# A change to a kernel

A Trainium2 kernel in Tile. Each change is traced through the code before it is run; then its result is given, and at the end why.

## The inputs

The reference program's inputs, by name, type and shape:

~~~text
x: float32 [32, 64, 1024]
itok_B_0_15: int32 [32]
itok_B_3_7: int32 [32]
L0_cond_weights: float32 [16, 64, 64]
L0_ffn_weight: float32 [1024, 1024]
L0_ffn_lora_A: float32 [8, 1024, 16]
L0_ffn_lora_B: float32 [8, 16, 1024]
L0_ffn_gw1: float32 [32, 1024]
L0_ffn_gb1: float32 [32]
L0_ffn_ln_gamma: float32 [32]
L0_ffn_ln_beta: float32 [32]
L0_ffn_gw2: float32 [8, 32]
L0_ffn_gb2: float32 [8]
L1_cond_weight: float32 [8, 1024, 1024]
L1_ffn_w_gate: float32 [2752, 1024]
L1_ffn_w_up: float32 [2752, 1024]
L1_ffn_w_down: float32 [1024, 2752]
~~~

## The kernel

This version passes the check below. Parts that the changes do not touch are left out, as marked.

~~~python
from contextlib import ExitStack
import numpy as np
import concourse.bass as bass
import concourse.tile as tile
from concourse import mybir
from concourse.bass import ds
from concourse._compat import with_exitstack
F32 = mybir.dt.float32
F16 = mybir.dt.float16
F8 = mybir.dt.float8e4
I32 = mybir.dt.int32
AF = mybir.ActivationFunctionType
ALU = mybir.AluOpType
AX = mybir.AxisListType
PSUM = bass.MemoryType.PSUM
DRAM = bass.MemoryType.DRAM
B, S, D = 32, 64, 1024
N = B * S
P = 128
KB = D // P
TB = 512
NTB = N // TB
# ... lines 23 to 25 left out
NL = 8
SLOTS = 17
E0, EN = 3, 5
I = 2752
NBLK = I // P
NJ = NBLK // 2
EPS = 1e-5
XS = 64.0
WS = 1024.0
DS = 1.0 / WS
# ... lines 36 to 58 left out
):
    nc = tc.nc
    V, A, G, T, SY = nc.vector, nc.scalar, nc.gpsimd, nc.tensor, nc.sync
    const = ctx.enter_context(tc.tile_pool(name="const", bufs=1))
    big = ctx.enter_context(tc.tile_pool(name="big", bufs=8))
    stp = ctx.enter_context(tc.tile_pool(name="stp", bufs=4))
    dram = ctx.enter_context(tc.tile_pool(name="dram", bufs=1, space=DRAM))
    x1d = dram.tile([KB // 2, NTB, P, 2, TB], F32, name="x1d")
    y1d = [dram.tile([SLOTS * P + N, w], F16, name=f"y1d{i}") for i, w in enumerate((1024, 512, 512))]
    y1e = dram.tile([SLOTS * P + TB, 512], F16, name="y1e")
# ... lines 69 to 72 left out
    sle_i = const.tile([1, 2, SLOTS], I32, name="sle_i")
    wru_i = const.tile([1, B], I32, name="wru_i")
    pru_i = const.tile([1, B], I32, name="pru_i")
    rare_i = const.tile([1, 1], I32, name="rare_i")
    ones32 = const.tile([P, P], F32, name="ones32")
    V.memset(ones32, 1.0)
    NACC = 44
    acc = const.tile([P, 3, NACC], F32, name="acc")
    V.memset(acc, 0.0)
    thr = const.tile([P, 8], F32, name="thr")
    wmp = ExitStack()
# ... lines 84 to 86 left out
    def split(hi, lo, src, scale, hi_eng=None, lo_eng=None):
        A.activation(hi, src, AF.Copy, scale=scale)
        (lo_eng or V).scalar_tensor_tensor(lo, src, scale, hi, ALU.mult, ALU.subtract)
    pvals = {}
    def pos_val(eng, b):
        if (eng, b) not in pvals:
            src, top = (pru_i, SLOTS * P + b * S) if eng is SY else (pos_i, min(b * P + S, SLOTS * P - S))
# ... lines 94 to 96 left out
    psB = ctx.enter_context(tc.tile_pool(name="psB", bufs=8, space=PSUM))
    l0 = ExitStack()
# ... lines 99 to 105 left out
    tabf = stp.tile([P, 16, S], F32, tag="st", name="tabf")
# ... lines 107 to 129 left out
    def router(t0, nt):
# ... lines 131 to 150 left out
        A.activation(var, var, AF.Sqrt, bias=epst, scale=1.0 / GH)
# ... lines 152 to 176 left out
        def top(src, o):
# ... lines 178 to 198 left out
        tb = q // 4
        y = y0[tb]
        cols = slice((q % 4) * P, (q % 4) * P + P)
        pg = psB.tile([P, 2, 160], F32, tag="ps", name=f"pg{q}")
# ... lines 203 to 208 left out
    def slot_table():
# ... lines 210 to 223 left out
        eq, m1, m2 = t("eq"), t("m1"), t("m2")
# ... lines 225 to 233 left out
        for _ in range(4):
            yield
        rkp = psB.tile([P, B], F32, tag="ps", name="rkp")[0:B]
# ... lines 237 to 269 left out
        for _ in range(4):
            yield
        sp = psB.tile([P, 2 * B + SLOTS], F32, tag="ps", name="sp")
        sep, sop, sfp = sp[0:B, 0:B], sp[0:B, B : 2 * B], sp[0:B, 2 * B :]
        for d, v in ((sep, m1), (sop, m3), (sfp, m4)):
            T.matmul(d, ones32[0:B, 0:B], v, start=True, stop=True)
            yield
        r = slice(0, 1)
        pf, so, rare, mx, sf = (t(nm, n)[r] for nm, n in (("pf", B), ("so", B), ("rare", 1), ("mx", 1), ("sf", SLOTS)))
        V.tensor_tensor(so, sop[r], half[r, 0:B], ALU.mult)
        yield
        V.tensor_tensor(pf, sep[r], ev[r, 0:B], ALU.mult)
# ... lines 282 to 284 left out
        V.scalar_tensor_tensor(pf, pf, 2.0, half[r, 0:B], ALU.mult, ALU.add)
        yield
        V.tensor_scalar(pf, pf, float(S), float(SLOTS * P - S), ALU.mult, ALU.min)
# ... lines 288 to 290 left out
        V.tensor_reduce(rare, ev[r, 0:B], AX.X, ALU.add)
        yield
        V.tensor_scalar(rare, rare, float(SLOTS), None, ALU.is_gt)
        yield
        V.tensor_scalar(so, idr[r], float(E0), None, ALU.is_lt)
        yield
        V.tensor_reduce(mx, so, AX.X, ALU.max)
# ... lines 298 to 300 left out
        V.tensor_copy(rare_i, rare)
        yield
        V.tensor_tensor(so, bat, pf, ALU.subtract)
        yield
        V.scalar_tensor_tensor(pf, so, rare, pf, ALU.mult, ALU.add)
        yield
        V.tensor_copy(pru_i, pf)
        yield
        V.tensor_scalar(wru_i, idr[r], 256.0, None, ALU.mult)
        yield
        V.tensor_scalar(sf, sfp[r], 256.0, -256.0 * E0, ALU.mult, ALU.add)
        yield
        V.tensor_scalar(sle_i[:, 0, :], sf, 0.0, None, ALU.max)
# ... lines 314 to 344 stand in the diff
            T.transpose(pt[:, t, :], tmp[:, tb * 4 + t, 0:128], eyes)
        sl_ = slice(tb * TB, tb * TB + TB)
        pf_ = pt.rearrange("p a b -> p (a b)")
        split(tws[:, 0, sl_], tws[:, 1, sl_], pf_, 1.0)
    wpool = wmp.enter_context(tc.tile_pool(name="wpool", bufs=2, side="right"))
    xtp = wmp.enter_context(tc.tile_pool(name="xtp", bufs=2, side="right"))
    wm = {}
    def load_wm(op):
        wm[op] = wpool.tile([P, 2, KB, 256], F16, tag="wm", name=f"wm{op}")
        for k in (0, 4):
            wf = stp.tile([P, 4, 256], F32, tag="st", name=f"wf{op}_{k}")
            SY.dma_start(wf, wmain[op, :, k : k + 4])
            yield
            split(wm[op][:, 0, k : k + 4], wm[op][:, 1, k : k + 4], wf, WS)
            yield
    def main_steps(op, o, tb):
        ps = psB.tile([P, TB], F32, tag="ps", name=f"ps{op}_{o}_{tb}")
        oc = slice(o * P, o * P + P)
        first = True
        for wh, yh in ((0, 0), (1, 0), (0, 1)):
            for k in range(KB):
                T.matmul(ps, wm[op][:, wh, k, oc], y0[tb][yh][:, k, :], start=first, stop=False)
                first = False
                yield ps
    def main_mm(op, o, tb):
        for ps in main_steps(op, o, tb):
            pass
        return ps
    def lora_mm(ps, op, o, tb):
        oc = slice(op * 256 + o * P, op * 256 + o * P + P)
        tk = slice(tb * TB, tb * TB + TB)
# ... lines 376 to 391 stand in the diff
                eng.tensor_copy(xsl[op][:, :, :, ds(pv, S)], hl[:, :, :, j * S : j * S + S])
    bb = nc.cur_bb.bb.instructions
    seen = [len(bb)]
    last_of = {}
    def strict():
        for ins in bb[seen[0] :]:
            e = ins.engine
            if e in (T.engine, V.engine, A.engine, G.engine, SY.engine):
                if e in last_of:
                    tc.add_manual_dep(
                        ins,
                        last_of[e],
                        mybir.DependencyInfo(mybir.DependencyClass.NoSync, mybir.DependencyReason.DATA),
                        reason="strict",
# ... lines 406 to 411 stand in the diff
                tc.add_manual_dep(
                    ins,
                    last_of[ins.engine],
                    mybir.DependencyInfo(mybir.DependencyClass.NoSync, mybir.DependencyReason.DATA),
                    reason="behind",
                )
    NQ = B // 2
    xf, xh, routers, tables = {}, {}, [], []
    POOL_LO = (8, 10, 12, 14)
    def fetch(q):
        if q < NQ:
            xf[q] = l0s.tile([P, D], F32, tag="xf", name=f"xf{q}", bufs=4)
            SY.dma_start(xf[q], x[q])
    def slack():
        for gen in (routers, tables, routers):
            if gen:
                run(gen[0])
    def split_x(q):
        if q >= NQ:
            return
        h = xh[q] = l0s.tile([P, 2, D], F16, tag="xh", name=f"xh{q}")
        A.activation(h[:, 0, :], xf[q], AF.Copy, scale=XS)
        if q in POOL_LO:
            G.tensor_tensor(xf[q], xf[q], c64.to_broadcast([P, D]), ALU.mult)
            G.tensor_tensor(h[:, 1, :], xf[q], h[:, 0, :], ALU.subtract)
        else:
            V.scalar_tensor_tensor(h[:, 1, :], xf[q], XS, h[:, 0, :], ALU.mult, ALU.subtract)
    def mix(q):
        tb = q // 4
        if q % 4 == 0:
            y0[tb] = [big.tile([P, KB, TB], F16, tag="big", name=f"y0_{tb}_{i}") for i in range(2)]
        y, h = y0[tb], xh[q]
        cols = slice((q % 4) * P, (q % 4) * P + P)
        for g in range(2):
            pc = psB.tile([P, 4, P], F32, tag="ps", name=f"pc{q}_{g}")
            for t in range(4):
                tt = slice((g * 4 + t) * P, (g * 4 + t) * P + P)
                T.matmul(pc[:, t, :], h[:, 0, tt], blk[:, q, 0, :], start=True, stop=False)
                T.matmul(pc[:, t, :], h[:, 0, tt], blk[:, q, 1, :], start=False, stop=False)
                T.matmul(pc[:, t, :], h[:, 1, tt], blk[:, q, 0, :], start=False, stop=True)
            split(y[0][:, g * 4 : g * 4 + 4, cols], y[1][:, g * 4 : g * 4 + 4, cols], pc, DS)
# ... lines 453 to 459 stand in the diff
    def ahead_steps():
        for u in order[:LA]:
            for n, ps in enumerate(main_steps(*u)):
                if n == 0:
                    ahead.append((ps, u))
                yield
    fill = ahead_steps()
    def run(gen, n=1):
        for _ in range(n):
            next(gen, None)
    A.activation(p1[:, 0:1], epst, AF.Sqrt)
    SY.dma_start(tabf, w0)
    SY.dma_start(crow, cond)
# ... lines 473 to 475 left out
    split(tab[:, :, 0, :], tab[:, :, 1, :], tabf, WS)
    for q in range(NQ):
        for h in range(2):
            b = 2 * q + h
            cv = G.value_load(crow[0:1, b : b + 1], min_val=0, max_val=15 * P)
            pr = slice(h * S, h * S + S)
            G.tensor_copy(
                blk[pr, q, :, h * S : h * S + S], tabw[pr, ds(cv, P)].rearrange("p (h d) -> p h d", h=2)
            )
    SY.dma_start(agf, ag)
# ... lines 486 to 488 left out
    split(ags[:, :, 0, :], ags[:, :, 1, :], agf, WS)
    SY.dma_start(gv, gvec.to_broadcast([P, gv.shape[1]]))
    wm0 = load_wm(0)
    ai = 0
    for q in range(NQ):
        fetch(q + 3)
        if q == 1:
            SY.dma_start(eyes, eye)
            run(wm0)
            tables.append(slot_table())
            run(tables[0])
        if q in (5, 9, 13):
            for r_ in routers:
                run(r_, 99)
            routers[:] = [router(q - 5, 4)]
        split_x(q + 2)
        slack()
        mix(q)
        if q >= 6:
            run(fill, 6)
        if q:
            down(q - 1)
# ... lines 511 to 517 stand in the diff
            lbf = stp.tile([P, D], F32, tag="st", name="lbf")
            SY.dma_start(lbf, lb)
        if q == 11:
            split(lbs[:, 0, :], lbs[:, 1, :], lbf, LBS)
    run(tables[0], 99)
    run(fill, 9)
    down(NQ - 1)
    run(routers[0], 99)
    lastr = router(NQ - 4, 4)
    run(lastr, 8)
    A.activation(p1[:, 0:1], epst, AF.Exp)
    run(lastr, 99)
    for _ in range(6):
        abs_step(ai)
        ai += 1
    run(fill, 58)
    cn = l0g.tile([P, 2, NE], F32, name="cn")
    V.tensor_reduce(cn[:, 0, :], oh1.rearrange("p t e -> p e t"), AX.X, ALU.add)
    V.tensor_reduce(cn[:, 1, :], oh2.rearrange("p t e -> p e t"), AX.X, ALU.add)
    cp = psB.tile([P, 2 * NE], F32, tag="ps", name="cp")
    T.matmul(cp, ones32, cn.rearrange("p k e -> p (k e)"), start=True, stop=True)
    A.activation(p2, p2, AF.Exp)
    V.tensor_scalar(p1, p2, 1.0, None, ALU.add)
    V.reciprocal(p1, p1)
    V.tensor_tensor(p2, p2, p1, ALU.mult)
    for _ in range(4):
        abs_step(ai)
        ai += 1
    run(fill, 10)
# ... lines 547 to 550 left out
    for o, p_, k in ((oh1, p1, 0), (oh2, p2, 1)):
        V.tensor_tensor(o, o, c3(p_), ALU.mult)
        V.tensor_tensor(o, o, b3(al[:, k, :]), ALU.mult)
    V.tensor_tensor(oh1, oh1, oh2, ALU.add)
    for tb in range(NTB):
        tv = tmp[:, tb * 4 : tb * 4 + 4, 0:128].rearrange("p t (e r) -> p t e r", r=R)
        V.tensor_tensor(
            tv, tv, oh1[:, tb * 4 : tb * 4 + 4, :].unsqueeze(3).to_broadcast([P, 4, NE, R]), ALU.mult
        )
    for tb in range(NTB):
        tw_block(tb)
        if tb == 0:
            run(fill, LA * 24)
# ... lines 564 to 635 stand in the diff
        return q
# ... lines 637 to 671 stand in the diff
        bound(qtail[:, h * 4 : h * 4 + 4], s_.bitcast(I32))
    yt = {}
    def load_y1(tb, part, js):
        k0, k1, src = ((0, 8, y1d[0]), None, (0, 4, y1d[1]), (4, 8, y1d[2] if tb else y1e))[part]
        key = (tb, part // 2)
        if key not in yt:
            yt[key] = (big if tb % 2 else big2).tile([P, KB, TB], F16, tag="big", name=f"yt{tb}_{part // 2}")
# ... lines 679 to 692 stand in the diff
                    z[:, 2 * r : 2 * r + 2].rearrange("p a b -> p (a b)"),
                    y[:, c * 4 + k, :], y[:, c * 4 + 2 + k, :], ALU.add,
                )
            V.tensor_tensor(z[:, 4:6], z[:, 1:4:2], z[:, 0:3:2], ALU.subtract)
            (V if tb == 0 else G).tensor_tensor(
                z[:, 6:8], z[:, 3:4].to_broadcast([P, 2, HT]), z[:, 1:5:3], ALU.subtract
            )
            V.tensor_tensor(z[:, 5], z[:, 4], z[:, 5], ALU.subtract)
            t = tt[(tb, c)]
            A.activation(t[:, k, 0], z[:, 4:8], AF.Copy)
            V.tensor_tensor(t[:, k, 1], z[:, 4:8], t[:, k, 0], ALU.subtract)
# ... lines 704 to 747 stand in the diff
                wf = wk[(c, k)].rearrange("p h e o -> p (h e o)")
                for j in range(gn):
                    s = g0 + j
                    xs = xsl[k // 2][:, :, k % 2, s * P : s * P + P]
                    for i, (xi, wi) in enumerate(((0, 0), (0, 1), (1, 0))):
                        T.matmul(
# ... lines 754 to 765 stand in the diff
            for yd_, c_ in ((yd, c0),) + (((y1e, 0),) if c == 3 and g0 < 8 else ()):
                G.dma_start(
# ... lines 768 to 787 stand in the diff
    xrp = ctx.enter_context(tc.tile_pool(name="xrp", bufs=2))
    ORDER = (1, 2, 5, 6, 7, 3, 4)
    PROD = {
        1: (A11, "B11"), 6: (S2, "T2"), 2: (A12, "B21"), 5: (S1, "T1"), 7: (S3, "T3"), 3: (S4, "B22"), 4: (A22, "T4"),
    }
    TI = {"T1": 0, "T4": 1, "T3": 2, "T2": 3}
    QI = {"B11": 0, "B21": 1, "B22": 2, "T1": 3, "T4": 4, "T3": 5, "T2": 6}
    qd, qpl = {}, {}
    for tb in range(NTB):
        def bsrc(which, kb, hl):
            c, k = kb // 2, kb % 2
            if which[0] == "T":
                return tt[(tb, c)][:, k, hl, TI[which], :]
            r, n = int(which[1]) - 1, int(which[2]) - 1
            return yt[(tb, r)][:, c * 4 + hl * 2 + k, n * HT : n * HT + HT]
# ... lines 803 to 813 stand in the diff
            nm = lambda j: f"qd{op}_{j}"
            qpl[op] = plp.tile([P, 4, P], F8, tag="qpl", name=f"qpl_{op}", bufs=3)
            for j in (A21, A11, A12, A22, S1, S2, S3, S4):
                q[j] = qdp.tile([P, NJ, P], F8, tag="qd", name=nm(j))
            qd[op] = q
            for n, d in ((0, q[A11]), (1, q[A12]), (3, q[A22]), (2, q[A21])):
                for h in range(2):
                    s_ = stp.tile([P, 5, P], F32, tag="st", name=f"ds{op}_{n}_{h}")
                    SY.dma_start(s_, wq[op, :, n * NJ + h * 5 : n * NJ + h * 5 + 5, :])
                    tc.keep_in_program_order(bound(d[:, h * 5 : h * 5 + 5], quotient(s_, 2)))
                    yield
            s_ = stp.tile([P, 4, P], F32, tag="st", name=f"ds{op}_p")
            SY.dma_start(s_, wq[op, :, 4 * NJ :, :])
            bound(qpl[op], quotient(s_, 2))
# ... lines 828 to 837 stand in the diff
            for j in (A11, A12, A22, S1, S2, S3, S4):
                tc.keep_in_program_order(SY.dma_start(qdd[op * 7 + j], qd[op][j].rearrange("p a b -> p (a b)")))
        def load_d(op):
            nm = lambda j: f"qe{tb}_{op}_{j}"
            qpl[op] = plp.tile([P, 4, P], F8, tag="qpl", name=f"qpe{tb}_{op}", bufs=3)
            SY.dma_start(qpl[op].rearrange("p a b -> p (a b)"), qpd[op])
            qd[op] = [None] * 7
            for j in (A11, A12, A22, S1, S2, S3, S4):
                qd[op][j] = qdp.tile([P, NJ, P], F8, tag="qd", name=nm(j))
                SY.dma_start(qd[op][j].rearrange("p a b -> p (a b)"), qdd[op * 7 + j])
        def quant_down():
# ... lines 849 to 854 left out
        groups = [(2 * j, 2 * j + 1) for j in range(NJ)] + [(NBLK - 1,)]
        ywork = [(p_, j) for p_ in (0, 2, 3) for j in range(TB // S)] if tb + 1 < NTB else []
# ... lines 857 to 859 left out
        for gi, g in enumerate(groups):
            if gi + 1 < len(groups):
                for i in groups[gi + 1]:
                    get_q(i)
            for p_, j in ywork[:3]:
                with tc.issue_after(sp_last[0].ins):
                    load_y1(tb + 1, p_, (j,))
            ywork = ywork[3:]
            nb = len(g)
            z = big.tile([P, 8, HT], F32, tag="big", name=f"z{tb}_{gi}")
# ... lines 870 to 873 left out
            for pi in ORDER:
                qi, which = PROD[pi]
                pk = new_ps(f"g{gi}_{pi}")
                for b, i in enumerate(g):
                    for kb in range(4):
                        for hl in range(2):
                            T.matmul(
                                pk[:, b, :], qg[i][:, qi, kb * P : kb * P + P], bsrc(which, kb, hl),
# ... lines 882 to 884 left out
                if pi == 1:
                    A.activation(za, pk, AF.Copy)
                elif pi == 2:
                    V.tensor_tensor(zd, pk, za, ALU.add)
                elif pi == 5:
                    A.activation(zc, pk, AF.Copy)
                elif pi == 6:
                    V.tensor_tensor(za, pk, za, ALU.add)
                    G.tensor_tensor(zb, za, zc, ALU.add)
                elif pi == 7:
                    V.tensor_tensor(za, pk, za, ALU.add)
                    G.tensor_tensor(zc, za, zc, ALU.add)
                elif pi == 3:
                    V.tensor_tensor(zb, pk, zb, ALU.add)
                    G.tensor_tensor(zb, zb, zc, ALU.mult)
# ... lines 900 to 903 left out
                if pi == 6 and pend:
                    pend.pop()()
            if nb == 2:
                qt = (big if gi >= 8 else inp).tile(
                    [P, 2, 7, HT], F16, tag="big" if gi >= 8 else "in", name=f"in{tb}_{gi}"
                )
                quads.append(qt)
                def finish_pair(z=z, qt=qt, za=za, zb=zb):
                    V.tensor_tensor(z[:, 4:6], zb, za, ALU.subtract)
                    (V if tb == 0 else G).tensor_tensor(z[:, 6:8], z[:, 3:4].to_broadcast([P, 2, HT]), z[:, 0:5:4], ALU.subtract)
                    V.tensor_tensor(z[:, 5], z[:, 4], z[:, 5], ALU.subtract)
                    tc.keep_in_program_order(A.activation(qt[:, 0], z[:, 1:8], AF.Copy, scale=gsc))
                    tc.keep_in_program_order(
                        V.scalar_tensor_tensor(qt[:, 1], z[:, 1:8], gsc, qt[:, 0], ALU.mult, ALU.subtract)
                    )
                pend.append(finish_pair)
            else:
# ... lines 921 to 926 stand in the diff
            for hl in range(2):
                T.matmul(
                    pt, qtail[:, k, :], yt[(tb, k // 4)][:, (k // 2 % 2) * 4 + hl * 2 + k % 2, :],
                    start=(k == 0 and hl == 0), stop=(k == KB - 1 and hl == 1),
                )
        gt_ = xrp.tile([P, TB], F32, tag="gt", name=f"gt{tb}", bufs=1)
        A.activation(gt_[:64], pt[:64], AF.Copy)
        V.tensor_tensor(gt_[:64], pt[64:128], gt_[:64], ALU.mult)
        A.activation(tail[:64], gt_[:64], AF.Copy, scale=gsc[:64])
        V.scalar_tensor_tensor(tail[64:128], gt_[:64], gsc[:64], tail[:64], ALU.mult, ALU.subtract)
        if tb:
            load_d(0)
        for op in range(4):
            if op + 1 < 4:
                load_d(op + 1)
            xr = xrp.tile([P, 2, 2, HT], F32, tag="xr", name=f"xr{tb}_{op}")
            SY.dma_start(xr.rearrange("p r n t -> p r (n t)"), x1d[op, tb])
            z = big.tile([P, 8, HT], F32, tag="big", name=f"zd{tb}_{op}")
            def plain(dst, r, n, start):
                cols = slice(n * HT, n * HT + HT)
                for i, (w_, m_) in enumerate(((2 * r, last[:, 0, n]), (2 * r, last[:, 1, n]), (2 * r + 1, tail[:, cols]))):
                    T.matmul(dst, qpl[op][:, w_, :], m_, start=(start and i == 0), stop=(i == 2))
            def put(dst, pk):
                V.scalar_tensor_tensor(dst, pk, fsc, dst, ALU.mult, ALU.add)
            z1, z5, zu = z[:, 0], z[:, 1:2], z[:, 2:3]
            for pi in ORDER:
                qi, which = PROD[pi]
                pk = new_ps(f"d{op}_{pi}")[:, 0]
                rn = {3: (0, 1), 4: (1, 0)}.get(pi)
                for j in range(NJ):
                    for hl in range(2):
                        T.matmul(
                            pk, qd[op][qi][:, j, :], quads[j][:, hl, QI[which], :],
                            start=(j == 0 and hl == 0), stop=(rn is None and j == NJ - 1 and hl == 1),
# ... lines 961 to 963 left out
                if pi == 1:
                    A.activation(z1, pk, AF.Copy, scale=fsc)
                    G.tensor_tensor(xr[:, 0, 0], xr[:, 0, 0], z1, ALU.add)
                elif pi == 6:
# ... lines 968 to 985 left out
            if tb + 1 < NTB:
                if op in (1, 2):
                    combos(tb + 1, op - 1)
                if op == 3:
                    for i in groups[0]:
                        qg[i] = qsp.tile([P, 8, 512], F8, tag="qs", name=f"qh{tb + 1}_{i}")
                        SY.dma_start(qg[i][:, 0:7].rearrange("p a b -> p (a b)"), qgd[i])
def kernel(**inputs):
# ... lines 994 to 998 left out
    xt = x.reshape(N, D).T.reshape(4, 2, P, NTB, TB).transpose(0, 3, 2, 1, 4)
# ... lines 1000 to 1007 left out
    w1 = a["L1_cond_weight"].reshape(NL, 4, 256, KB, P).transpose(1, 3, 4, 0, 2)
# ... lines 1009 to 1016 left out
    wq = np.concatenate(
# ... lines 1018 to 1044 left out
        nc.dram_tensor(k, v.shape, mybir.dt.from_np(v.dtype), kind="ExternalInput").ap() for k, v in arrs.items()
# ... lines 1046 to 1052 left out
~~~

## The check

Each version is built for the chip and then run in the instruction-level simulator with its race detector on. The run must end, and the outputs must be finite and agree with the reference within bounds. A version can fail by a data race, a semaphore race, a deadlock, NaN or inf, wrong values, a read of memory that it has not written, or a refusal by the build. The simulator fills memory that was never written with NaN and refuses most reads of bytes that still belong to an earlier tile. Tile gives a tile its slot at its first write; tiles of one tag take their slots in the order in which the code first writes them, while other ready work may be reordered; a deadlock over slots is found when the kernel is built.

## Change 1, to the kernel above

~~~diff
--- before.py
+++ after.py
@@ -314,31 +314,35 @@
         yield
         V.tensor_scalar(sle_i[:, 1, :], sf, 0.0, 256.0 * EN, ALU.max, ALU.add)
         yield
-    def abs_step(i):
+    def abs_load(i):
         if i < 2 * NBLK:
             s_ = stp.tile([P, 4, 256], F32, tag="st", name=f"ab{i}")
             SY.dma_start(s_, gu[i // 2, :, (i % 2) * 4 : (i % 2) * 4 + 4])
-            for m in range(2):
-                v = s_[:, :, m * P : m * P + P]
-                A.activation(v, v, AF.Abs, accum_out=acc[:, m, i : i + 1])
         elif i == 2 * NBLK:
             s_ = stp.tile([P, KB, P], F32, tag="st", name=f"ab{i}")
             SY.dma_start(s_, gut)
+        else:
+            op, h = divmod(i - 2 * NBLK - 1, 6)
+            n = 8 if h < 5 else 4
+            s_ = stp.tile([P, n, P], F32, tag="st", name=f"ab{i}")
+            SY.dma_start(s_, wq[op, :, h * 8 : h * 8 + n, :])
+        return s_
+    def abs_work(i, s_):
+        def add(v, m, n, top=P):
+            A.activation(v, v, AF.Abs, accum_out=acc[0:top, m, n : n + 1])
+        if i <= 2 * NBLK:
+            w = P if i < 2 * NBLK else 64
             for m in range(2):
-                v = s_[:, :, m * 64 : m * 64 + 64]
-                A.activation(v, v, AF.Abs, accum_out=acc[:, m, i : i + 1])
-        elif i < 2 * NBLK + 25:
-            op, h = divmod(i - 2 * NBLK - 1, 6)
-            s_ = stp.tile([P, 8, P], F32, tag="st", name=f"ab{i}")
-            if h < 5:
-                SY.dma_start(s_, wq[op, :, h * 8 : h * 8 + 8, :])
-                A.activation(s_, s_, AF.Abs, accum_out=acc[:, 2, op * 5 + h : op * 5 + h + 1])
-            else:
-                SY.dma_start(s_[:, 0:4, :], wq[op, :, 40:44, :])
-                v = s_[:, 0:4:2, :]
-                A.activation(v, v, AF.Abs, accum_out=acc[:, 2, 20 + op : 21 + op])
-                v = s_[0:64, 1:4:2, :]
-                A.activation(v, v, AF.Abs, accum_out=acc[0:64, 2, 24 + op : 25 + op])
+                add(s_[:, :, m * w : m * w + w], m, i)
+            return
+        op, h = divmod(i - 2 * NBLK - 1, 6)
+        if h < 5:
+            add(s_, 2, op * 5 + h)
+        else:
+            add(s_[:, 0:4:2, :], 2, 20 + op)
+            add(s_[0:64, 1:4:2, :], 2, 24 + op, 64)
+    def abs_step(i):
+        abs_work(i, abs_load(i))
     def tw_block(tb):
         pt = psB.tile([P, 4, P], F32, tag="ps", name=f"pt{tb}")
         for t in range(4):
@@ -376,16 +380,18 @@
         for i, (wh, yh) in enumerate(((0, 0), (1, 0), (0, 1))):
             T.matmul(ps, lbs[:, wh, oc], tws[:, yh, tk], start=False, stop=(i == 2))
     xtiles = {}
+    def load_xt(n):
+        op, o, tb = order[n] if n < len(order) else (0, 1, 0)
+        if o == 0:
+            xtiles[(op, tb)] = xtp.tile([P, 2, TB], F32, tag="xt", name=f"xt{op}_{tb}", bufs=3)
+            SY.dma_start(xtiles[(op, tb)], xt[op, tb])
     def finish(ps, op, o, tb):
-        if o == 0:
-            xtiles[tb] = xtp.tile([P, 2, TB], F32, tag="xt", name=f"xt{op}_{tb}")
-            SY.dma_start(xtiles[tb], xt[op, tb])
-        xx = xtiles[tb]
+        xx = xtiles[(op, tb)]
         V.scalar_tensor_tensor(xx[:, o, :], ps, PS_, xx[:, o, :], ALU.mult, ALU.add)
         if o == 1:
-            G.dma_start(x1d[op, tb], xx)
             hl = xtp.tile([P, 2, 2, TB], F16, tag="hl", name=f"hl{op}_{tb}")
             split(hl[:, 0], hl[:, 1], xx, XS)
+            SY.dma_start(x1d[op, tb], xx)
             eng = V
             for j in range(TB // S):
                 pv = pos_val(eng, tb * (TB // S) + j)
@@ -406,6 +412,11 @@
                     )
                 last_of[e] = ins.name
         seen[0] = len(bb)
+    def start_strict(instrs):
+        nonlocal bb
+        bb = instrs
+        seen[0] = len(bb)
+        last_of.clear()
     def behind():
         for ins in bb[seen[0] :]:
             if ins.engine in last_of and ins.engine != SY.engine:
@@ -453,7 +464,7 @@
             slack()
     order = [(op, o, tb) for op in range(2) for tb in range(NTB) for o in range(2)]
     order += [
-        (op, o, tb) for op, tbs in ((2, (0, 1)), (3, (0, 1)), (3, (2, 3)), (2, (2, 3))) for tb in tbs for o in range(2)
+        (op, o, tb) for op, tbs in ((2,(0,1)),(3,(0,1)),(3,(2,3)),(2,(2,3))) for tb in tbs for o in range(2)
     ]
     LA = 6
     ahead = []
@@ -511,7 +522,7 @@
             slack()
         if q in (2, 3, 4):
             run(wm0)
-        if q >= 6:
+        if q >= 4:
             abs_step(ai)
             ai += 1
         if q == 9:
@@ -564,72 +575,24 @@
     wm1 = load_wm(1)
     run(wm1, 4)
     strict()
-    def scales():
-        sm = const.tile([P, 3], F32, name="sm")
-        V.tensor_reduce(sm, acc, AX.X, ALU.add)
-        tp = psB.tile([P, 3], F32, tag="ps", name="tp")
-        T.matmul(tp, ones32, sm, start=True, stop=True)
-        V.tensor_scalar(thr[:, 5:8], tp, 1.0 / (I * D), None, ALU.mult)
-        V.tensor_scalar(nin, thr[:, 5:8], EPS, -1.0, ALU.add, ALU.mult)
-        V.reciprocal(nin, nin)
-        V.tensor_tensor(gsc, thr[:, 5:6], thr[:, 6:7], ALU.mult)
-        V.tensor_scalar(gsc, gsc, 1.0 / XS, None, ALU.mult)
-        V.tensor_scalar(fsc, thr[:, 7:8], -1.0 / XS, None, ALU.mult)
     nin = const.tile([P, 3], F32, name="nin")
     gsc = const.tile([P, 1], F32, name="gsc")
     fsc = const.tile([P, 1], F32, name="fsc")
-    wk = {}
-    def load_w1(c, k):
-        pool, tag = (
-            (wkx, "wkx") if (c, k) in ((0, 6), (0, 7), (2, 0), (2, 1))
-            else (big2 if (c, k) in ((1, 0), (1, 1), (2, 2), (2, 3)) else big, "big")
-        )
-        t = pool.tile([P, 2, EN, 256], F16, tag=tag, name=f"wk{c}_{k}")
-        wk[(c, k)] = t
-        for e, n in ((0, 3), (3, EN - 3)):
-            s_ = stp.tile([P, n, 256], F32, tag="st", name=f"w1s{c}_{k}_{e}")
-            SY.dma_start(s_, w1[c, k, :, E0 + e : E0 + e + n])
-            split(t[:, 0, e : e + n], t[:, 1, e : e + n], s_, WS)
-    l0.close()
-    xslp = ExitStack()
-    xpool = xslp.enter_context(tc.tile_pool(name="xslp", bufs=1))
-    wkx = xslp.enter_context(tc.tile_pool(name="wkx", bufs=2))
-    xsl = []
-    for op in range(4):
-        t = xpool.tile([P, 2, 2, SLOTS * P], F16, name=f"xsl{op}")
-        G.memset(t.rearrange("p a b c -> p (a b c)").bitcast(F32), 0.0)
-        xsl.append(t)
-    for ps, u in ahead:
-        lora_mm(ps, *u)
-        finish(ps, *u)
-    es = []
-    for n_, u in enumerate(order[LA:]):
-        op, o, tb = u
-        if (op, o) == (1, 0) and tb in (0, 3):
-            run(load_wm(2 + tb // 3), 4)
-        ps = main_mm(*u)
-        lora_mm(ps, *u)
-        finish(ps, *u)
-        if n_ == 0:
-            rare_v = nc.values_load(rare_i[0:1, 0:1], min_val=0, max_val=1)
-        for _ in range(4):
-            abs_step(ai)
-            ai += 1
-        if n_ < SLOTS:
-            es.append([
-                T.value_load(sle_i[0:1, h, n_ : n_ + 1], min_val=h * EN * 256, max_val=(h * EN + EN - 1) * 256)
-                for h in range(2)
-            ])
-    KS = (0, 1, 2, 3, 6, 7, 4, 5)
-    for k in KS:
-        load_w1(0, k)
-    behind()
-    wmp.close()
-    YD = ((y1d[0], 0), (y1d[0], 512), (y1d[1], 0), (y1d[2], 0))
-    big2 = ctx.enter_context(tc.tile_pool(name="big2", bufs=2, side="right"))
-    qsp = ctx.enter_context(tc.tile_pool(name="qsp", bufs=4, side="right"))
-    cd = ExitStack()
-    cdp = cd.enter_context(tc.tile_pool(name="cdp", bufs=2, side="right"))
+    def scales(m0, m1):
+        sm = const.tile([P, m1 - m0], F32, name=f"sm{m0}")
+        V.tensor_reduce(sm, acc[:, m0:m1, :], AX.X, ALU.add)
+        yield
+        tp = psB.tile([P, m1 - m0], F32, tag="ps", name=f"tp{m0}")
+        T.matmul(tp, ones32, sm, start=True, stop=True)
+        th, iv = thr[:, m0:m1], nin[:, m0:m1]
+        V.tensor_scalar(th, tp, 1.0 / (I * D), None, ALU.mult)
+        V.tensor_scalar(iv, th, EPS, -1.0, ALU.add, ALU.mult)
+        V.reciprocal(iv, iv)
+        if m0 == 0:
+            V.tensor_tensor(gsc, thr[:, 0:1], thr[:, 1:2], ALU.mult)
+            V.tensor_scalar(gsc, gsc, 1.0 / XS, None, ALU.mult)
+        else:
+            V.tensor_scalar(fsc, thr[:, 2:3], -1.0 / XS, None, ALU.mult)
     def quotient(src, m):
         q = src.bitcast(I32)
         A.activation(q, src, AF.Copy, scale=nin[:, m : m + 1])
@@ -637,35 +600,127 @@
     def bound(dst, q):
         return V.tensor_scalar(dst, q, -1.0, 1.0, ALU.max, ALU.min, saturate=False)
     A11, A12, A22, S1, S2, S3, S4, A21 = range(8)
-    def left_sums(q, only=None):
-        sums = (
-            (S1, A21, A22, ALU.add),
-            (S2, S1, A11, ALU.subtract),
-            (S3, A11, A21, ALU.subtract),
-            (S4, A12, S2, ALU.subtract),
-        )
-        for d, a, b, op in sums if only is None else sums[only : only + 1]:
+    def left_sums(q, which):
+        sums = {
+            S1: (A21, A22, ALU.add),
+            S2: (S1, A11, ALU.subtract),
+            S3: (A11, A21, ALU.subtract),
+            S4: (A12, S2, ALU.subtract),
+        }
+        ins = None
+        for d in which:
+            a, b, op = sums[d]
             ins = G.tensor_tensor(q[d], q[a], q[b], op, saturate=False)
-            if only is not None:
-                tc.keep_in_program_order(ins)
+        return ins
     qg, sp_last = {}, [None]
-    def quant_gu(i, h):
-        if h == 0:
-            qg[i] = qsp.tile([P, 8, 512], F8, tag="qs", name=f"qg{i}")
-        q = qg[i]
+    def quant_load(i, h):
         s_ = stp.tile([P, 4, 256], F32, tag="st", name=f"gs{i}_{h}")
         sp_last[0] = SY.dma_start(s_, gu[i, :, h * 4 : h * 4 + 4])
+        return s_
+    def quant_gu(i, h, pool):
+        quant_work(i, h, pool, quant_load(i, h))
+    def quant_work(i, h, pool, s_):
+        if h == 0:
+            qg[i] = pool.tile([P, 8, 512], F8, tag="qs", name=f"qg{i}")
+        q = qg[i]
         for m in range(2):
             quotient(s_[:, :, m * P : m * P + P], m)
         d = q[:, A12 : A22 + 1] if h else q[:, A11 : A21 + 1 : A21 - A11]
         bound(d.rearrange("p m (k o) -> p k m o", o=P), s_.bitcast(I32).rearrange("p k (m o) -> p k m o", m=2))
-        if h == 1:
-            left_sums([q[:, j] for j in range(8)])
+        if h == 0:
+            left_sums([q[:, j] for j in range(8)], (S3,))
+        else:
+            left_sums([q[:, j] for j in range(8)], (S1, S2, S4))
             G.dma_start(qgd[i], q[:, 0:7].rearrange("p a b -> p (a b)"))
+    wk = {}
+    W1X = {(1, 2), (1, 3), (1, 4), (1, 5), (2, 6), (2, 7), (3, 0), (3, 1)}
+    E2 = ((0, 3), (3, EN - 3))
+    def w1_load(c, k, e):
+        e0, n = E2[e]
+        s_ = stp.tile([P, n, 256], F32, tag="st", name=f"w1s{c}_{k}_{e}")
+        SY.dma_start(s_, w1[c, k, :, E0 + e0 : E0 + e0 + n])
+        return s_
+    def w1_work(c, k, e, s_):
+        if e == 0:
+            pool, tag = (w1x, "w1") if (c, k) in W1X else (big2 if (c, k) in ((1, 0), (1, 1)) else big, "big")
+            t = pool.tile([P, 2, EN, 256], F16, tag=tag, name=f"wk{c}_{k}")
+            wk[(c, k)] = t
+        t, (e0, n) = wk[(c, k)], E2[e]
+        split(t[:, 0, e0 : e0 + n], t[:, 1, e0 : e0 + n], s_, WS)
+    def load_w1(c, k):
+        for e in range(2):
+            w1_work(c, k, e, w1_load(c, k, e))
+    l0.close()
+    xslp = ExitStack()
+    xpool = xslp.enter_context(tc.tile_pool(name="xslp", bufs=1))
+    qmp = ExitStack()
+    qm = qmp.enter_context(tc.tile_pool(name="qm", bufs=2))
+    xsl = []
+    for op in range(4):
+        t = xpool.tile([P, 2, 2, SLOTS * P], F16, name=f"xsl{op}")
+        G.memset(t.rearrange("p a b c -> p (a b c)").bitcast(F32), 0.0)
+        xsl.append(t)
+    for n_ in range(1):
+        load_xt(n_)
+    for n_, (ps, u) in enumerate(ahead):
+        load_xt(n_ + 1)
+        lora_mm(ps, *u)
+        finish(ps, *u)
+    es = []
+    KS = (0, 1, 2, 3, 6, 7, 4, 5)
+    W1AT = (19, 19, 20, 20, 24, 24, 25, 25)
+    NGU, NABS, nquant = 2 * NBLK + 1, 2 * NBLK + 25, 0
+    for n_, u in enumerate(order[LA:]):
+        op, o, tb = u
+        if (op, o) == (1, 0) and tb in (0, 3):
+            run(load_wm(2 + tb // 3), 4)
+        load_xt(n_ + LA + 1)
+        ps = main_mm(*u)
+        lora_mm(ps, *u)
+        finish(ps, *u)
+        if n_ == 0:
+            rare_v = nc.values_load(rare_i[0:1, 0:1], min_val=0, max_val=1)
+        if ai >= NGU:
+            started -= 1
+            if started == 0:
+                run(scales(0, 2), 2)
+        for _ in range(4 if ai < NGU else 1 if n_ < 22 else 0):
+            if ai < NABS:
+                abs_step(ai)
+                ai += 1
+                if ai == NGU:
+                    started = 3
+                    break
+        if ai >= NGU and started <= 0 and n_ < 22:
+            for _ in range(1):
+                quant_gu(*divmod(nquant, 2), qm)
+                nquant += 1
+        for k, at in zip(KS, W1AT):
+            if n_ == at:
+                load_w1(0, k)
+        if n_ < SLOTS:
+            es.append([
+                T.value_load(sle_i[0:1, h, n_ : n_ + 1], min_val=h * EN * 256, max_val=(h * EN + EN - 1) * 256)
+                for h in range(2)
+            ])
+    if nquant % 2:
+        quant_gu(nquant // 2, 1, qm)
+        nquant += 1
+    behind()
+    qmp.close()
+    wmp.close()
+    YD = ((y1d[0], 0), (y1d[0], 512), (y1d[1], 0), (y1d[2], 0))
+    big2 = ctx.enter_context(tc.tile_pool(name="big2", bufs=2, side="right"))
+    qsp = ctx.enter_context(tc.tile_pool(name="qsp", bufs=3, side="right"))
+    cd = ExitStack()
+    cdp = cd.enter_context(tc.tile_pool(name="cdp", bufs=2, side="right"))
+    w1x = cd.enter_context(tc.tile_pool(name="w1x", bufs=4, side="right"))
     qtail = const.tile([P, KB, P], F8, name="qtail")
-    def quant_tail(h):
+    def tail_load(h):
         s_ = stp.tile([P, 4, P], F32, tag="st", name=f"gst{h}")
         SY.dma_start(s_, gut[:, h * 4 : h * 4 + 4])
+        return s_
+    def tail_work(h, s_):
         for m in range(2):
             c_ = slice(m * 64, m * 64 + 64)
             quotient(s_[:, :, c_], m)
@@ -679,14 +734,16 @@
         for j in js:
             rv = pos_val(SY, tb * (TB // S) + j)
             SY.dma_start_transpose(yt[key][:, k0:k1, j * S : j * S + S], src[ds(rv, S), :])
-    tt = {}
+    tt, zy = {}, {}
     def combos(tb, c):
         HT = TB // 2
         if c == 0:
             for c_ in range(2):
                 tt[(tb, c_)] = big.tile([P, 2, 2, 4, HT], F16, tag="big", name=f"tt{tb}_{c_}")
         for k in range(2):
-            z = big.tile([P, 8, HT], F32, tag="big", name=f"zy{tb}_{c}_{k}")
+            if tb or c == 0:
+                zy[k] = big.tile([P, 8, HT], F32, tag="big", name=f"zy{tb}_{c}_{k}")
+            z = zy[k]
             for r in range(2):
                 y = yt[(tb, r)]
                 V.tensor_tensor(
@@ -704,44 +761,64 @@
     def rare_ids():
         pks = [psB.tile([S, 256], F32, tag="ps", name=f"pr{c}") for c in range(4)]
         with tc.If(rare_v > 0):
-            with tc.tile_pool(name="rp", bufs=2, side="right") as rp:
-                for b in range(B):
-                    wv = SY.value_load(wru_i[0:1, b : b + 1], min_val=0, max_val=(NL - 1) * 256)
-                    t0 = b % (TB // S) * S
-                    for k in range(KB):
-                        xr_ = rp.tile([P, S], F32, tag="rx", name=f"rx{b}_{k}")
-                        SY.dma_start(xr_, x1d[k // 2, b // (TB // S), :, k % 2, t0 : t0 + S])
-                        xs = rp.tile([P, 2, S], F16, tag="rh", name=f"rh{b}_{k}")
-                        split(xs[:, 0], xs[:, 1], xr_, XS)
-                        s_ = stp.tile([P, 4, 256], F32, tag="st", name=f"rs{b}_{k}")
-                        SY.dma_start(s_, w1[:, k].rearrange("c p e o -> p c (e o)")[:, :, ds(wv, 256)])
-                        wr = cdp.tile([P, 2, 4, 256], F16, tag="yo", name=f"wr{b}_{k}")
-                        split(wr[:, 0], wr[:, 1], s_, WS)
-                        for c in range(4):
-                            for i, (xi, wi) in enumerate(((0, 0), (0, 1), (1, 0))):
-                                T.matmul(
-                                    pks[c], xs[:, xi, :], wr[:, wi, c], start=(k == 0 and i == 0), stop=(k == KB - 1 and i == 2)
-                                )
+            for b in range(B):
+                wv = SY.value_load(wru_i[0:1, b : b + 1], min_val=0, max_val=(NL - 1) * 256)
+                t0 = b % (TB // S) * S
+                for k in range(KB):
+                    xr_ = stp.tile([P, S], F32, tag="st", name=f"rx{b}_{k}")
+                    SY.dma_start(xr_, x1d[k // 2, b // (TB // S), :, k % 2, t0 : t0 + S])
+                    xs = stp.tile([P, 2, S], F16, tag="st", name=f"rh{b}_{k}")
+                    split(xs[:, 0], xs[:, 1], xr_, XS)
+                    s_ = stp.tile([P, 4, 256], F32, tag="st", name=f"rs{b}_{k}")
+                    SY.dma_start(s_, w1[:, k].rearrange("c p e o -> p c (e o)")[:, :, ds(wv, 256)])
+                    wr = cdp.tile([P, 2, 4, 256], F16, tag="yo", name=f"wr{b}_{k}")
+                    split(wr[:, 0], wr[:, 1], s_, WS)
                     for c in range(4):
-                        yo = rp.tile([S, 2, 256], F16, tag="ro", name=f"ro{c}_{b}")
-                        split(yo[:, 0, :], yo[:, 1, :], pks[c], DS)
-                        yd, c0 = YD[c]
-                        r0 = SLOTS * P + b * S
-                        for yd_, c_ in ((yd, c0),) + (((y1e, 0),) if c == 3 and b < TB // S else ()):
-                            G.dma_start(yd_[r0 : r0 + S, c_ : c_ + 512], yo.rearrange("p h o -> p (h o)"))
-    NC = 4
-    NPRE = tuple(range(NBLK))
-    pre = [lambda h=h: quant_tail(h) for h in range(2)] + [lambda i=i, h=h: quant_gu(i, h) for i in NPRE for h in range(2)]
-    share = {0: (0, 4, 4, 4, 0), 1: (3, 3, 3, 3, 0), 2: (3, 3, 3, 3, 0), 3: (3, 3, 3, 3, 0)}
+                        for i, (xi, wi) in enumerate(((0, 0), (0, 1), (1, 0))):
+                            T.matmul(
+                                pks[c], xs[:, xi, :], wr[:, wi, c], start=(k == 0 and i == 0), stop=(k == KB - 1 and i == 2)
+                            )
+                for c in range(4):
+                    yo = cdp.tile([S, 2, 256], F16, tag="yo", name=f"ro{c}_{b}")
+                    split(yo[:, 0, :], yo[:, 1, :], pks[c], DS)
+                    yd, c0 = YD[c]
+                    r0 = SLOTS * P + b * S
+                    for yd_, c_ in ((yd, c0),) + (((y1e, 0),) if c == 3 and b < TB // S else ()):
+                        G.dma_start(yd_[r0 : r0 + S, c_ : c_ + 512], yo.rearrange("p h o -> p (h o)"))
+    NC, AHEAD = 4, 4
+    SHARE = ((1, 2, 2, 1, 1), (1, 2, 2, 1, 2), (2, 3, 3, 3, 2), (2, 1, 0, 0, 0))
+    DABS = (2, 2, 2, 2)
+    W1GI = (((0, 1), (2, 3), (4, 5), (), (6, 7)), ((0, 1), (2, 3), (4, 5), (), (6, 7)), ((0, 1), (2, 3), (), (), (4, 5, 6, 7)))
+    GROUPS = ((0, 4), (4, 4), (8, 3), (11, 3), (14, 3))
+    items = [("q", (i // 2, i % 2)) for i in range(nquant, 2 * NBLK)] + [("t", (h,)) for h in range(2)]
+    dabs = [("a", (i,)) for i in range(ai, NABS)]
+    loads = {"q": quant_load, "t": tail_load, "a": abs_load, "w": w1_load}
+    works = {"q": lambda i, h, s_: quant_work(i, h, qsp, s_), "t": tail_work, "a": abs_work, "w": w1_work}
+    def take(its, n):
+        r = its[:n]
+        its[:n] = []
+        return r
+    plan = []
+    for c in range(NC):
+        for gi in range(len(GROUPS)):
+            p_ = [("w", (c + 1, k, e)) for k in W1GI[c][gi] for e in range(2)] if c + 1 < NC else []
+            if c or gi:
+                p_ += take(dabs, DABS[c]) + take(items, SHARE[c][gi])
+            plan.append(p_)
+    plan[-1] += dabs + items
+    queue = [it for p_ in plan for it in p_]
+    loaded, done = [], [0]
+    def run_items(its):
+        for kind, v in its:
+            while len(loaded) < min(len(queue), done[0] + AHEAD):
+                kd, v_ = queue[len(loaded)]
+                loaded.append(loads[kd](*v_))
+            works[kind](*v, loaded[done[0]])
+            done[0] += 1
+    fscale = scales(2, 3)
     for c in range(NC):
         yd, c0 = YD[c]
-        if c == 3:
-            load_y1(0, 0, range(TB // S))
-            load_y1(0, 2, range(TB // S))
-        for gi, (g0, gn) in enumerate(((0, 4), (4, 4), (8, 3), (11, 3), (14, 3))):
-            if gi == 4 and c + 1 < NC:
-                for k in range(2, KB):
-                    load_w1(c + 1, k)
+        for gi, (g0, gn) in enumerate(GROUPS):
             pss = [psB.tile([P, 256], F32, tag="ps", name=f"pk{c}_{g0 + j}") for j in range(gn)]
             ks = KS if c == 0 else range(KB)
             for k in ks:
@@ -754,12 +831,13 @@
                             pss[j], xs[:, xi, :], wf[:, ds(es[s][wi], 256)],
                             start=(k == ks[0] and i == 0), stop=(k == ks[-1] and i == 2),
                         )
-            if gi == 0:
-                if c == 0:
-                    rare_ids()
-                if c + 1 < NC:
-                    for k in range(2):
-                        load_w1(c + 1, k)
+            if gi == 0 and c == 0:
+                rare_ids()
+                start_strict(nc.cur_bb.bb.instructions)
+            run_items(plan[c * len(GROUPS) + gi])
+            for part, at in ((0, 16), (2, 16), (3, 17)):
+                if c * len(GROUPS) + gi == at:
+                    load_y1(0, part, range(TB // S))
             yo = cdp.tile([P, 4, 2, 256], F16, tag="yo", name=f"yo{c}_{g0}")
             for j in range(gn):
                 split(yo[:, j, 0, :], yo[:, j, 1, :], pss[j], DS)
@@ -768,20 +846,19 @@
                     yd_[g0 * P : g0 * P + gn * P, c_ : c_ + 512].rearrange("(s p) w -> p s w", p=P),
                     yo[:, 0:gn].rearrange("p s h o -> p s (h o)"),
                 )
-            if c == 0 and gi == 0:
-                scales()
-            for _ in range(share[c][gi]):
-                if pre:
-                    pre.pop(0)()
-            if c == 3 and gi == 1:
-                load_y1(0, 3, range(TB // S))
-    for f in pre:
-        f()
+            if c * len(GROUPS) + gi in (9,10):
+                run(fscale)
+            for c_, at in ((0, 2), (1, 4)):
+                if c == 3 and gi == at:
+                    combos(0, c_)
+    strict()
     cd.close()
     xslp.close()
-    for c in range(2):
-        combos(0, c)
+    for c_, at in ((0, 2), (1, 4)):
+        if at > 4:
+            combos(0, c_)
     HT = TB // 2
+    qsq = ctx.enter_context(tc.tile_pool(name="qsq", bufs=1, side="right"))
     inp = ctx.enter_context(tc.tile_pool(name="inp", bufs=8))
     plp = ctx.enter_context(tc.tile_pool(name="plp", bufs=2))
     qdp = ctx.enter_context(tc.tile_pool(name="qdp", bufs=12))
@@ -803,11 +880,8 @@
         def new_ps(nm):
             return psB.tile([P, 2, HT], F32, tag="ps", name=f"{nm}_{tb}")
         def get_q(i):
-            if tb == 0 and i not in NPRE:
-                for h in range(2):
-                    quant_gu(i, h)
-            else:
-                qg[i] = qsp.tile([P, 8, 512], F8, tag="qs", name=f"qh{tb}_{i}")
+            if True:
+                qg[i] = (qsq if i % 4 == 3 else qsp).tile([P, 8, 512], F8, tag="qs", name=f"qh{tb}_{i}")
                 sp_last[0] = SY.dma_start(qg[i][:, 0:7].rearrange("p a b -> p (a b)"), qgd[i])
         def quant_d(op, prev):
             q = [None] * 8
@@ -828,10 +902,10 @@
             yield
             if prev is not None:
                 put_d(prev)
-            for i in range(4):
+            for i in (S1, S2, S3, S4):
                 for h in range(2):
                     cut = lambda v: v[:, h * 5 : h * 5 + 5]
-                    left_sums([cut(v) for v in q], i)
+                    tc.keep_in_program_order(left_sums([cut(v) for v in q], (i,)))
                     yield
         def put_d(op):
             tc.keep_in_program_order(SY.dma_start(qpd[op], qpl[op].rearrange("p a b -> p (a b)")))
@@ -921,6 +995,8 @@
                 last = plp.tile([P, 2, 2, HT], F16, tag="last", name=f"last{tb}")
                 A.activation(last[:, 0], z[:, 0:2], AF.Copy, scale=gsc)
                 V.scalar_tensor_tensor(last[:, 1], z[:, 0:2], gsc, last[:, 0], ALU.mult, ALU.subtract)
+        if tb == 0:
+            behind()
         tail = plp.tile([P, TB], F16, tag="tail", name=f"tail{tb}")
         pt = psB.tile([P, TB], F32, tag="ps", name=f"pt{tb}")
         for k in range(KB):
~~~

### Trace

1. The hunks, in the diff's order.
- `abs_step` splits into `abs_load` (an `st` tile and a DMA) and `abs_work` (A, columns of `acc`).
- `xt` tiles are prefetched by `load_xt`, `bufs=3`, keyed `(op, tb)`. The `x1d` store moves from G to SY.
- `start_strict` is new. `order` is only reformatted. `abs_step` starts at q=4.
- `scales(m0, m1)` becomes a generator on `thr`, `nin`, `gsc`, `fsc`.
- `left_sums` now takes `which`; `quant_*` and `w1_*` split load from work. Pools `qm` and `w1x` come in and `wkx` goes. Loading of `wk(0,k)` moves into the main loop.
- `qsp` goes from 4 to 3, `qsq` is new, and `rp` is replaced by tags `st` and `yo`.
- The layer-1 loop gets `plan`, `run_items`, early `combos` and a second `strict()`. `get_q`, `quant_d` and a `behind()` change in the tail.

2. Does `abs_load` read the same rows? For i=43..66, `divmod(i - 43, 6)` gives op 0..3, h 0..5. At h=5, n=4 and rows 40..43 are read, as before. Columns written are 0..42 for m=0,1 and 0..27 for m=2, inside NACC=44. An index of 67 would give op=4, but `if ai < NABS` with NABS=42+25=67 stops it. Closed.

3. Counts by hand. The q loop now gives 12 steps (q=4..15), then 6 and 4 follow: ai=22 on the printed lines. In the main loop, n_=0..4 add 4 each (42). At n_=5 ai becomes 43=NGU, `started = 3`, break. `started` is decremented at n_=6, 7 and 8, and never read before it is set, because `ai >= NGU` is tested first. At n_=8 `run(scales(0, 2), 2)` passes the single yield and finishes. `quant_gu` runs for n_=8..21: 14 halves, i=0..6, an even count. ai ends at 43+16=59, so `dabs` holds 59..66.

4. Is `nin` ready before `quotient`? `nin[:, 0:2]` is written at n_=8 in the code before the first `quant_gu`, and `acc[:, 0:2, 0:43]` is filled by then. The new columns `thr[:, 0:3]` replace 5:8 consistently in `gsc` and `fsc`. For m=2, the eight `dabs` items go two at a time into c=0, gi=1..4. `fscale` reduces at flat index 9 and finishes at 10, so `nin[:, 2]` and `fsc` precede the tail. Closed.

5. `xt`: `order` has 32 units. `load_xt(0)`, then 1..6 in the `ahead` loop, then `n_ + LA + 1` = 7 upward; index 32 falls to `(0, 1, 0)`, which loads nothing. Every `(op, tb)` is loaded before `finish` reads it. The store `SY.dma_start(x1d[op, tb], xx)` reads `xx` after the update; Tile orders the later `x1d` reads. Closed.

6. Can `wk(0,k)` take `big` slots held by `y0`? With LA=6, tb 0 last appears at index 21 (n_=15), tb 1 at 23 (n_=17), tb 2 at 29 (n_=23), tb 3 at 31 (n_=25). `W1AT` loads four at 19 and 20, two at 24, two at 25, each after that trip's matmuls. Each pair of freed slots matches. The `W1AT` maximum 25 is also the last n_. Closed.

7. `left_sums`: at h=0 the slice `A11 : A21 + 1 : A21 - A11` is 0:8:7, so A11 and A21 exist and S3 is legal. At h=1 S1 precedes S2 and S2 precedes S4. `qgd` is stored after all. `quant_d` keeps the order S1..S4. At most two `qs` tiles are alive, so `qm` (2) and `qsp` (3) suffice.

8. The second `strict()` pins each engine to code order from after `rare_ids()`; `start_strict` points `bb` at the block after the If. Does any first write wait for an instruction later on an engine it blocks? For `st`: the load of item d+3 is issued before work d, and needs the slot of item d-1, already worked. Four slots, AHEAD=4. None is preloaded across the If, because `run_items` starts after it. Item counts: 28 halves plus 2 tails = 30; SHARE takes 6+8+13+3 = 30. Each plan piece is consumed exactly.

9. `wk` slots under that order. c=1: (1,0),(1,1) in `big2`, (1,2)..(1,5) fill `w1x`, and (1,6),(1,7) go to `big` after the last c=0 matmuls. c=2: (2,0)..(2,5) take the six free `big` slots; (2,6),(2,7) come after the last c=1 matmuls. c=3: (3,0),(3,1) take the two free `w1x` slots, (3,2),(3,3) the slots of (1,6),(1,7), and (3,4)..(3,7) come after the last c=2 matmuls. No wait runs backwards. `big2` is then free for the two `yt` tiles.

10. Hazard: `combos(0, 0)` at c=3, gi=2. `big` holds (3,2)..(3,7), six slots. `zy0` and `tt(0,0)` make eight, and `zy0` stays alive for c=1 through `z = zy[k]`. `zy1` is a ninth first write, on V. Does V deadlock? It waits for a `wk(3,k)` release, which follows the gi=4 matmuls on T. Those need three banks for gi=3 and three for gi=4, six of eight, with gi=2's splits already earlier on A and V. gi=3's splits stand behind `zy1` on V, but T needs none of them. gi=3 and gi=4 have no items. So T finishes, slots free, and V goes on. `tt(0,1)` is first written after gi=4. It stalls without a cycle.

11. Data for `combos`: parts 0 and 2 load at index 16, after c=0..2 stored `y1d[0]` and `y1d[1]`. Part 3 reads `y1e` at index 17, after gi=0 and gi=1 of c=3 stored its rows. All transposes are on SY, one stream; the Trainium skill's DMA page warns of corruption only between different transposing streams. The new PSUM reads stay on V and A. Closed.

12. Inside the If, `rx`, `rh` and `rs` use three of four `st` slots per k, `rx` and `rs` released by the splits and `rh` by the matmuls. `yo` tiles are released by matmuls or stores. `get_q`: tiles 0,1,2 in `qsp`, 3 in `qsq`, repeating; four alive at most. `behind()` in the tail points only to earlier instructions.

13. Space in layer 1, bytes per partition: `big` 65536, `stp` 16384, `xsl` 69632, `big2` 16384, `qsp` 12288, `cdp` 8192, `w1x` 20480: 208896. The Trainium skill's SBUF page gives about 208 KiB usable, leaving about 3,900 for `const`. Printed `const` tiles come to roughly 2.8 KiB, `qtail` 1024, `acc` 528 and `ones32` 512 among them. The old peak, with `wkx` and `rp`, was 205824. The main phase adds 4096 for `xt` and trades 10240 for 8192. Remaining `const` tiles and the l0 pools are left out, so the total cannot be closed; the printed part fits.

14. Forecast: a pass. The riskiest new access is the first write of `zy1` under strict order; gi=3 and gi=4 needing only six of `bufs=8` banks closes it. What stays open is a refusal for space from the left-out tiles.

Verdict before the run: it passes the check (chance of passing: 76 in 100).

### Result

The version passed the check.

## Why change 1 passed

A near version deadlocked:

~~~text
DeadlockException: Deadlock detected!
Tile gs15_1_11966 (needed by I-11967, InstDMACopy from kernel.py::617) is waiting for a slot of tag 'st' of pool 'stp' (bufs=4); all of that tag's slots are held by w1s3_4_0_11856, w1s3_4_1_11860, w1s3_5_0_11869, w1s3_5_1_11961.
Tile wk3_4_11963 (needed by I-11964, InstActivation from kernel.py::88) is waiting for a slot of tag 'big' of pool 'big' (bufs=8); all of that tag's slots are held by wk2_0_11096, wk2_1_11105, wk2_2_11231, wk2_3_11240, wk2_4_11350, wk2_5_11359, wk3_2_11844, wk3_3_11853.
[cut]
~~~

From that version to this one (the hunks that bear on the fault; 10 others are left out):

~~~diff
--- before.py
+++ after.py
@@ -785,7 +787,7 @@
                         G.dma_start(yd_[r0 : r0 + S, c_ : c_ + 512], yo.rearrange("p h o -> p (h o)"))
     NC, AHEAD = 4, 4
-    SHARE = ((1, 2, 2, 1, 1), (1, 2, 2, 1, 2), (1, 2, 2, 1, 2), (1, 1, 1, 0, 0))
+    SHARE = ((1, 2, 2, 1, 1), (1, 2, 2, 1, 2), (2, 3, 3, 3, 2), (2, 1, 0, 0, 0))
     DABS = (2, 2, 2, 2)
-    W1GI = ((0, 1,), (2, 3,), (4, 5,), (6,), (7,))
+    W1GI = (((0, 1), (2, 3), (4, 5), (), (6, 7)), ((0, 1), (2, 3), (4, 5), (), (6, 7)), ((0, 1), (2, 3), (), (), (4, 5, 6, 7)))
     GROUPS = ((0, 4), (4, 4), (8, 3), (11, 3), (14, 3))
     items = [("q", (i // 2, i % 2)) for i in range(nquant, 2 * NBLK)] + [("t", (h,)) for h in range(2)]
@@ -800,9 +802,8 @@
     for c in range(NC):
         for gi in range(len(GROUPS)):
-            p_ = [("w", (c + 1, k, e)) for k in W1GI[gi] for e in range(2)] if c + 1 < NC else []
+            p_ = [("w", (c + 1, k, e)) for k in W1GI[c][gi] for e in range(2)] if c + 1 < NC else []
             if c or gi:
                 p_ += take(dabs, DABS[c]) + take(items, SHARE[c][gi])
             plan.append(p_)
-    print("LEFT", len(dabs), len(items))
     plan[-1] += dabs + items
     queue = [it for p_ in plan for it in p_]
~~~

The version holds because `W1GI[2]` places `(4, 5, 6, 7)` at c=2, gi=4, where `run_items` follows that group's matmuls in the code.

The near version loaded k=4, 5 at gi=2 of c=0, 1 and 2. At c=2, `wk3_4` then needs a ninth `big` slot. The message lists the holders as `wk2_0` to `wk2_5`, `wk3_2` and `wk3_3`, with an `InstActivation` waiting. Each of the six `wk2` tiles is read again by gi=4's matmuls of its own `k`.

In code order that activation stands before gi=2's `split` of `pss`, and `strict()` pins A to that order. So gi=2 keeps three PSUM banks, and gi=3 and gi=4 need three each: nine against `bufs=8`. gi=4 stalls at the first write of its third bank, in its first `k`, so no `wk2` slot is freed. The bank part is likely, since the message is cut. The four `st` holders are the `wk3_4` and `wk3_5` loads, and `gs15_1` is the next item, as `nquant` 14 predicts.

At gi=4 the matmuls wait on no later A or V work, because gi=2 and gi=3 are already split. The rule is the task's slot-at-first-write rule plus the code's strict edges. `zy1` at c=3, gi=2 likewise needs only six banks, because `combos` follows the splits.

On a chip. No chip run of this version is shown, and a pass in the simulator leaves that open.

The trace in hindsight. The forecast was right. Step 9 decided it: "(3,4)..(3,7) come after the last c=2 matmuls" is what the near version broke. Step 10 ran the same bank count for `zy1` and closed it; step 14 ranked that access riskiest, although the near run stuck on `wk3_4`.

One number is false. Step 13's "roughly 2.8 KiB" for the printed `const` tiles: their sizes sum to 2524 bytes, about 2.5 KiB, or 2720 with padding to 32 bytes. The pool sums 208896 and 205824 recount correctly.

The pass settles step 13's open space doubt, which rested on left-out tiles. The message's `gs15_1`, half 31, also agrees with step 3's 14 halves, though that count rested partly on left-out lines.

To carry over. When weight loads are moved between groups under strict per-engine order, check whether a tile's first write stands ahead of PSUM splits on its engine, and whether the matmuls that free its slot still have enough banks without those splits.
